# A change to a kernel

A Trainium2 kernel in raw Bass. Each change is traced through the code before it is run; then its result is given, and at the end why.

## The inputs

From the reference program:

~~~python
kernel_name = 'mk_cond_seq_d2_seqx_r2_6e005e'
~~~

The reference program's inputs, by name, type and shape:

~~~text
x: float32 [2, 2048, 512]
cond_1024: float32 [2, 512]
mask_BxSxSx11_ik0: int32 [2, 2048, 2048, 11]
L0_cond_Wq: float32 [512, 512]
L0_cond_bq: float32 [512]
L0_cond_Wk: float32 [512, 512]
L0_cond_bk: float32 [512]
L0_cond_Wv: float32 [512, 512]
L0_cond_bv: float32 [512]
L0_cond_Wo: float32 [512, 512]
L0_cond_bo: float32 [512]
L0_cond_Wln1: float32 [512, 1024]
L0_cond_bln1: float32 [1024]
L0_cond_Wln2: float32 [512, 1024]
L0_cond_bln2: float32 [1024]
L0_cond_W1: float32 [512, 2048]
L0_cond_b1: float32 [2048]
L0_cond_W2: float32 [2048, 512]
L0_cond_b2: float32 [512]
L1_cond_W_self: float32 [512, 1024]
L1_cond_b_self: float32 [512]
L1_cond_w_bias: float32 [11]
L1_cond_b_bias: float32 []
L1_cond_Wq: float32 [2, 512, 512]
L1_cond_bq: float32 [2, 512]
L1_cond_Wk: float32 [2, 512, 512]
L1_cond_bk: float32 [2, 512]
L1_cond_Wout: float32 [2, 16, 32, 512]
L1_cond_bout: float32 [2, 512]
~~~

## The kernel

This version passes the check below. Parts that the changes do not touch are left out, as marked.

~~~python
from contextlib import ExitStack
import numpy as np
import concourse.bass as bass
from concourse import mybir
F32 = mybir.dt.float32
F32R = mybir.dt.float32r
I32 = mybir.dt.int32
ALU = mybir.AluOpType
ACT = mybir.ActivationFunctionType
AX = mybir.AxisListType
B, S, D = 2, 2048, 512
H, HD = 16, 32
FF = 4 * D
NK = D // 128
NG, L = 20, 11
NB = B * NG
# ... lines 17 to 24 left out
NT = B * S // 128
NU = B * (H // 4) * NCH
NGRP = 16 * NU
TRI = ((0, 0), (0, 1), (1, 0))
WG = 16 * 2 * NG // 128
# ... lines 30 to 60 left out
        self.bank, self.before = {}, {}
# ... lines 62 to 73 left out
        self.bank[what] = 3 + len(self.uses) % 4
        self.before[what] = self.uses[-4] if len(self.uses) > 3 else None
        self.uses.append(what)
class Front:
# ... lines 78 to 80 left out
        self.ps, self.ident, self.sc1, self.mhalf, self.bst, self.mv, self.ve, self.rstd, self.s_ssv, self.s_mh = shared
# ... lines 82 to 93 left out
    def pool_rstd(self, ci):
        pool, s, c = self.pool, ci % 2, self.first + ci
        pool.wait_ge(self.s_aggr, NK * (c + 1))
        pool.tensor_scalar(self.ve[:, s, :], self.mv[:, s, :, 1], EPS, None, ALU.add).then_inc(self.s_var, 1)
# ... lines 98 to 100 left out
    def dve_scale(self, ci, ts):
        dve, s = self.dve, ci % 2
        dve.wait_ge(self.s_rstd, self.first + ci + 1)
        for t in ts:
            dve.tensor_scalar(self.xin[:, t, :], self.xin[:, t, :], self.mv[:, s, t, 0:1], self.rstd[:, s, t:t + 1],
                              ALU.subtract, ALU.mult).then_inc(self.s_norm, 1)
# ... lines 107 to 130 left out
def program(nc, a):
# ... lines 132 to 134 left out
    ao_d = nc.dram_tensor("ao_d", [NT, 128, D], F32, kind="Internal").ap()
# ... lines 136 to 143 left out
    with ExitStack() as ctx:
        cursor = [(nc.sbuf_base + 31) // 32 * 32]
        def sem(name):
            return ctx.enter_context(nc.semaphore(name))
        def place(name, shape, at, dt=F32):
            return nc.alloc_sbuf_tensor_at(name, list(shape), dt, offset=at)
        def take(name, shape, dt=F32):
            at = cursor[0]
            cursor[0] += (4 * int(np.prod(shape[1:])) + 31) // 32 * 32
            return place(name, shape, at, dt)
        ps = ctx.enter_context(nc.psum_tensor("ps", [128, 8, 512], F32))
# ... lines 155 to 162 left out
        s_ident, s_mh, s_ssp, s_ssv = sem("s_ident"), sem("s_mh"), sem("s_ssp"), sem("s_ssv")
        s_wln = [sem(f"s_wln{i}") for i in range(4)]
        s_sml = [sem(f"s_sml{i}") for i in range(2)]
        s_wh, s_wlo = sem("s_wh"), sem("s_wlo")
        fsems = [sem(n) for n in ("s_x", "s_stats", "s_aggr", "s_var", "s_rstd", "s_norm", "s_turn", "s_hf", "s_hi", "s_lo")]
# ... lines 168 to 191 left out
        s_cz = sem("s_cz")
        s_sst = sem("s_sst")
        s_wt = [sem(f"s_wt{j}") for j in range(4)]
        s_bias = sem("s_bias")
        s_pad = sem("s_pad")
        s_kd = [sem(f"s_kd{i}") for i in range(2)]
        s_qd = [sem(f"s_qd{i}") for i in range(4)]
        s_md, s_mm, s_mr, s_nm, s_nt, s_nh = (sem(n) for n in ("s_md", "s_mm", "s_mr", "s_nm", "s_nt", "s_nh"))
        s_qst = [sem(f"s_qst{i}") for i in range(8)]
        s_vst = [sem(f"s_vst{i}") for i in range(4)]
        s_qm, s_qh, s_ql, s_vm, s_vev = (sem(n) for n in ("s_qm", "s_qh", "s_ql", "s_vm", "s_vev"))
# ... lines 203 to 214 left out
        s_vq = [sem(f"s_vq{i}") for i in range(4)]
        s_ao = sem("s_ao")
        s_dma = [sem(f"s_dma{i}") for i in range(2)]
        (s_sc, s_exp, s_pv, s_add, s_end, s_accs, s_accv, s_rec, s_an, s_on, s_wo) = (
            sem(n) for n in ("s_sc", "s_exp", "s_pv", "s_add", "s_end", "s_accs", "s_accv", "s_rec", "s_an", "s_on",
# ... lines 220 to 224 left out
        def pe_ss_row(i, half):
            pe.wait_ge(s_cz, 2)
# ... lines 227 to 232 left out
        def act_ss_row(i):
            act.wait_ge(s_ssp, 3 * i + 1)
            act.activation(ssT[:, 0, :], ps[:, 7, :], ACT.Copy).then_inc(s_sst, 1)
# ... lines 236 to 244 left out
        def dve_cond():
            dve.memset(cond4[:, :, :], 0.0).then_inc(s_cz, 1)
            dve.wait_ge(s_cz, 1)
            dve.wait_ge(s_sml[0], 32)
            dve.tensor_copy(cond4[:, :, 0:B], condT[:, :, :]).then_inc(s_cz, 1)
        def dve_ss_add(i):
# ... lines 251 to 253 left out
            dve.tensor_reduce(both, parts[:, :, 0:B, :], AX.X, ALU.add).then_inc(s_ssv, 1)
            dve.wait_ge(s_sml[i], 32 - 16 * i)
            dve.wait_ge(s_ssv, 3 * i + 1)
            dve.tensor_tensor(both, both, bln[:, i, :].unsqueeze(2).to_broadcast([128, 2 * NK, B]),
                              ALU.add).then_inc(s_ssv, 1)
            dve.wait_ge(s_ssv, 3 * i + 2)
            dve.tensor_scalar(sc1[:, i, 0, :, :], sc1[:, i, 0, :, :], 1.0, None, ALU.add).then_inc(s_ssv, 1)
# ... lines 261 to 419 left out
        def act_split(n, dst, src, landed, count):
            act.wait_ge(landed, count)
            act.activation(dst, src, ACT.Copy).then_inc(s_wh, 1)
# ... lines 423 to 457 left out
        def dve_qkv():
# ... lines 459 to 475 left out
            for ci in range(NC8):
                if ci == 1:
                    dve_ss_row(1)
                for j in range(12):
# ... lines 480 to 495 left out
                    if j < 8:
# ... lines 497 to 502 left out
                        dve.scalar_tensor_tensor(
                            out=st[:, r1, :], in0=ps[:, bank, :], scalar=bqk[:, j // 4, j % 4:j % 4 + 1],
                            in1=st[:, r1 - 1, :].bitcast(F32), op0=ALU.add, op1=ALU.subtract).then_inc(s_ql, 1)
                    else:
# ... lines 507 to 510 left out
                        dve.tensor_tensor(vst[:, t, :], ps[:, bank, :], bvB[:, :], ALU.add).then_inc(s_vev, 1)
        def pool_qkv():
# ... lines 513 to 519 left out
            for ci in range(NC8 - 1):
                fa.pool_rstd(ci + 1)
                if ci == 1:
                    pool.wait_ge(s_ssv, 6)
                    pool.wait_ge(s_ssp, 6)
                    pool.dma_start(ksb[0][96:128, :, :].bitcast(F32).rearrange("p h (c n) -> p (h c) n", n=CH),
                                   pad[96:128, :].unsqueeze(1).to_broadcast([32, 16, CH])).then_inc(s_pad, 16)
                    pool.dma_start(qsb[96:128, :, :, :].bitcast(F32).rearrange("p s h n -> p (s h) n"),
                                   pad[96:128, :].unsqueeze(1).to_broadcast([32, 12, CH])).then_inc(s_pad, 16)
# ... lines 529 to 695 left out
        def act_values(v):
# ... lines 697 to 699 left out
            act.activation(accv[:, v % 2, :], ps[:, 7, :], ACT.Copy).then_inc(s_accv, 1)
# ... lines 701 to 719 left out
        def dve_add(kt):
# ... lines 721 to 725 left out
            dve.tensor_tensor(accumulator(v, 0), accumulator(v, 0), pt[:, exp_slot(16 * v + kt), :, :],
                              ALU.add).then_inc(s_add, 1)
# ... lines 728 to 757 left out
        def pool_values(v):
            pool.wait_ge(s_rec, 4 * v + 4)
            pool.wait_ge(s_accv, v + 1)
            pool.tensor_tensor(accs[:, v % 2, :], accv[:, v % 2, :], accs[:, v % 2, :], ALU.mult).then_inc(s_an, 1)
        def pool_attention():
# ... lines 763 to 766 left out
            for g in range(NGRP):
                v, kt = divmod(g, 16)
                for d in range(2):
                    if kt in dma_tiles(v, d):
# ... lines 771 to 775 left out
                        pool.dma_start(accumulator(v, 1 + d), pt[:, exp_slot(g), :, :],
                                       accum_op=ALU.add).then_inc(s_dma[d], 16)
                if v < NU - 1 and kt in ADD_POOL:
# ... lines 779 to 783 left out
                    pool.tensor_tensor(accumulator(v, 0), accumulator(v, 0), pt[:, exp_slot(g), :, :],
                                       ALU.add).then_inc(s_add, 1)
                if v < NU - 1 and kt == 15:
                    pool.wait_ge(s_dma[1], dma_count(v, 1, dma_tiles(v, 1)[-1]))
                    pool.wait_ge(s_add, add_count(v, 15))
                    pool.tensor_tensor(accumulator(v, 0), accumulator(v, 0), accumulator(v, 2), ALU.add).then_inc(s_add, 1)
# ... lines 790 to 858 left out
        s_a3 = [sem(f"s_a3{i}") for i in range(3)]
        s_a8 = s_a3 + s_vq + [s_kd[0]]
        n_a8 = [0, 0, 0] + 4 * [B * H // 4] + [3 * B * H // 4]
        s_x3 = [sem(f"s_x3{i}") for i in range(5)]
        s_x2 = [sem(f"s_x2{i}") for i in range(5)]
        s_oh, s_ol, s_om, s_ob, s_oo = (sem(n) for n in ("s_oh", "s_ol", "s_om", "s_ob", "s_oo"))
# ... lines 865 to 913 left out
        def sp_out():
# ... lines 915 to 917 left out
            for t in range(NT):
                if t + 2 < NT:
                    sp_load_residual(t + 2)
                if t and t + 7 < NT:
# ... lines 922 to 955 left out
        def pe_out():
            for t in range(1, NT):
                pe_out_tile(t)
        def act_out_turn(t):
# ... lines 960 to 964 left out
            act.activation(aT[:, t % 4, 0, :], ao_slot(t), ACT.Copy).then_inc(s_oh, 1)
        def act_out():
            act_out_turn(2)
            for t in range(NT):
                if t + 3 < NT:
# ... lines 970 to 978 left out
        def dve_out():
            dve_out_turn(2)
            for t in range(NT):
                if t + 3 < NT:
# ... lines 983 to 985 left out
                dve.tensor_tensor(x2[:, t % 5, :], ps[:, (1, 2, 0)[t % 3], :], x2[:, t % 5, :], ALU.add).then_inc(s_oo, 1)
# ... lines 987 to 998 left out
        def pool_out():
            pool.wait_ge(s_bias, 64)
            for t in range(NT):
# ... lines 1002 to 1006 left out
                pool.tensor_tensor(x2[:, t % 5, :], x2[:, t % 5, :], boB[:, :], ALU.add).then_inc(s_ob, 1)
        def out_over(eng):
            eng.wait_ge(s_om, NT)
            eng.wait_ge(s_oo, NT)
# ... lines 1011 to 1013 left out
            for j in range(5):
                eng.wait_ge(s_x2[j], 16 * ((NT - 1 - j) // 5 + 1))
# ... lines 1016 to 1020 left out
        s_f1, s_g, s_gh, s_gl, s_f2, s_rb, s_ro = (sem(n) for n in (
# ... lines 1022 to 1044 left out
        rows = early("rows", 128, B, D + 640, dt=F32R)
# ... lines 1046 to 1051 left out
        kvr = early("kvr", 128, 2, B, NK, 4, 2, NG)
        khT = early("khT", 128, 2, NK, NB)
        khb = early("khb", 128, 2, B, NK, 4 * NG)
# ... lines 1055 to 1057 left out
        s_cw_o1, s_small, s_x40, s_rz = sem("s_cw_o1"), sem("s_small"), sem("s_x40"), sem("s_rz")
        (s_xT, s_xTc, s_nz, s_nzm, s_nzb, s_prep, s_qt, s_qtc, s_kvm, s_kv, s_rowm, s_rhi,
         s_rlo, s_khm, s_kh, s_wwm, s_wwa, s_wwd, s_ggm, s_ggh, s_ggl, s_vwm, s_vw, s_wvh, s_wvl) = (
            sem(n) for n in ("s_xT", "s_xTc", "s_nz", "s_nzm", "s_nzb", "s_prep",
                             "s_qt", "s_qtc", "s_kvm", "s_kv", "s_rowm", "s_rhi", "s_rlo", "s_khm", "s_kh", "s_wwm",
                             "s_wwa", "s_wwd", "s_ggm", "s_ggh", "s_ggl", "s_vwm", "s_vw", "s_wvh", "s_wvl"))
# ... lines 1064 to 1099 left out
        def pe_graph_start(f):
# ... lines 1101 to 1106 left out
            elif f == 2:
                pe.wait_ge(s_nz, 2)
                pe.matmul(ps[:, 7, 0:NB], nz40[:, 1:2].to_broadcast([NB, 128]), ident[0:NB, 0:NB],
# ... lines 1110 to 1136 left out
            elif f == 9:
                pe.wait_ge(s_rlo, 1)
                pe_kh(0, 7)
        def pe_ff():
            pe.wait_ge(s_accs, NU)
            pe_ff1(0)
            for q in range(NQ):
                if q == 0:
                    pe.wait_ge(s_oo, NT)
# ... lines 1146 to 1153 left out
        def act_rows(i, bank, w):
            act.wait_ge(s_rowm, i + 1)
            if i:
                act.wait_ge(s_rlo, 3 * i)
            act.activation(rt[:, 0, 0:w].bitcast(F32R), ps[0:4, bank, 0:w], ACT.Copy).then_inc(s_rhi, 1)
        def act_graph_start(f):
            if f == 1:
                act.wait_ge(s_xT, 1)
                act.activation(xT40.rearrange("p k n -> p (k n)"), ps[:, 6, 0:NK * NB], ACT.Copy).then_inc(s_xTc, 1)
            elif f in (7, 8):
                act_rows(f - 7, 14 - f, D)
        def act_ff():
            act.wait_ge(s_ol, NT)
# ... lines 1167 to 1197 left out
        def dve_rows(i, b, bank, c0, w):
            hi, lo = rt[:, 0, 0:w], rt[:, 1, 0:w]
            dve.wait_ge(s_rhi, i + 1)
            dve.tensor_tensor(lo, ps[0:4, bank, 0:w], hi, ALU.subtract).then_inc(s_rlo, 1)
            dve.wait_ge(s_rlo, 3 * i + 1)
            dve.tensor_scalar(lo, lo, sel[:, 1:2], None, ALU.mult).then_inc(s_rlo, 1)
            dve.wait_ge(s_rlo, 3 * i + 2)
            dve.wait_ge(s_rz, 1)
            dve.scalar_tensor_tensor(out=rows[0:4, b, c0:c0 + w], in0=hi, scalar=sel[:, 0:1], in1=lo, op0=ALU.mult,
                                     op1=ALU.add).then_inc(s_rlo, 1)
        def dve_kh(d, bank):
            dve.wait_ge(s_khm, d + 1)
            dve.tensor_tensor(khT[:, d, :, :], ps[:, bank, 0:NK * NB].rearrange("p (k n) -> p k n", n=NB),
                              colb[:, 3 + d, :].unsqueeze(2).to_broadcast([128, NK, NB]), ALU.add).then_inc(s_kht, 1)
            khT4 = khT[:, d, :, :].rearrange("p k (b n) -> p k b n", b=B)
            dve.wait_ge(s_kht, d + 1)
            for b in range(B):
                dve.tensor_tensor(
                    khb[:, d, b, :, :].rearrange("p g (h n) -> p g h n", n=NG),
                    khT4[:, :, b, :].unsqueeze(2).to_broadcast([128, NK, 4, NG]),
                    m4.unsqueeze(1).unsqueeze(3).to_broadcast([128, NK, 4, NG]), ALU.mult).then_inc(s_kh, 1)
        s_kht = sem("s_kht")
        def dve_graph_start(f):
            if f == 1:
                dve.wait_ge(s_x40, 32)
                dve.tensor_reduce(nz40[:, 0:1], x40[0:NB, :], AX.X, ALU.add).then_inc(s_nz, 1)
# ... lines 1224 to 1228 left out
            elif f == 6:
# ... lines 1230 to 1233 left out
                dve.tensor_tensor(
                    kvt.rearrange("p k (b n) -> p k b n", b=B),
                    nzb.rearrange("p (b n) -> p b n", b=B).unsqueeze(1).to_broadcast([128, NK, B, NG]),
                    qtT.unsqueeze(3).to_broadcast([128, NK, B, NG]), ALU.mult).then_inc(s_kv, 1)
                dve.wait_ge(s_kv, 1)
                dve.wait_ge(s_small, 16 * NSMALL)
                dve.tensor_tensor(kvt, kvt, colb[:, 0, :].unsqueeze(2).to_broadcast([128, NK, NB]),
                                  ALU.add).then_inc(s_kv, 1)
                dve.wait_ge(s_kv, 2)
                dve.wait_ge(s_kvm, 1)
                dve.tensor_tensor(kvT, kvt, ps[:, 6, 0:NK * NB].rearrange("p (k n) -> p k n", n=NB),
                                  ALU.add).then_inc(s_kv, 1)
# ... lines 1246 to 1249 left out
        def dve_ff():
            out_over(dve)
            dve_gelu(0)
            for q in range(NQ):
# ... lines 1254 to 1267 left out
                if f == NF - 1:
                    for t in range(4):
                        dve.wait_ge(s_f2, 4 * q + t + 1)
                        dve.wait_ge(s_rb, 4 * ci + t + 1)
                        dve.tensor_tensor(res[:, t, :], ps[:, t, :], res[:, t, :], ALU.add).then_inc(s_ro, 1)
                if ci == LAST:
                    dve_graph_start(f)
        def pool_graph_start(f):
            if f == 1:
                pool.memset(rows.rearrange("p b n -> p (b n)").bitcast(F32), 0.0).then_inc(s_rz, 1)
# ... lines 1278 to 1280 left out
            elif f == 2:
                pool.wait_ge(s_small, 16 * NSMALL)
                pool.tensor_copy(lc[:, :, :, 0:2], condT2.rearrange("p k b -> p b k").unsqueeze(3)
                                 .to_broadcast([128, B, NK, 2])).then_inc(s_prep, 1)
                pool.tensor_copy(lb[:, :, :, 2:4], colb[:, 1:3, :].unsqueeze(3)
                                 .to_broadcast([128, 2, NK, 2])).then_inc(s_prep, 1)
            elif f == 6:
# ... lines 1288 to 1290 left out
                for b in range(B):
                    for d in range(2):
                        pool.tensor_copy(kvr[:, d, b, :, :, d, :], kvT4[:, :, b, :].unsqueeze(2)
                                         .to_broadcast([128, NK, 4, NG])).then_inc(s_prep, 1)
                pool.wait_ge(s_f2, 4 * (NF * LAST + 8))
                wl = wn[:, :, D:D + 8].rearrange("p k (b n) -> p k b n", b=B)
                pool.tensor_copy(wl[:, :, :, 0:2], qtT.unsqueeze(3).to_broadcast([128, NK, B, 2])).then_inc(s_prep, 1)
                for b in range(B):
                    pool.tensor_copy(wl[:, :, b, 2:4], colb[:, 0, :].unsqueeze(2)
                                     .to_broadcast([128, NK, 2])).then_inc(s_prep, 1)
        def pool_ff():
            out_over(pool)
            pool.wait_ge(s_bias, 96)
            for ci in range(NC8):
                for t in range(4):
                    pool.wait_ge(s_rd[t], 16 * (n_rd[t] + ci + 1))
                    pool.tensor_tensor(res[:, t, :], res[:, t, :], b2B[:, :], ALU.add).then_inc(s_rb, 1)
# ... lines 1308 to 1328 left out
        def sp_graph_start(f):
            if f == 0:
# ... lines 1331 to 1334 left out
                for b in range(B):
                    sp.dma_start(x40[NG * b:NG * b + NG, :], x3_d[S * b:S * b + NG, :]).then_inc(s_x40, 16)
                for dst, src in ((condT2, a["condT"].rearrange("(k p) b -> p k b", p=128)),
# ... lines 1338 to 1341 left out
                                 (onb, a["c_on"]), (wbB[:, 0:11], row("wb", 11)), (wbB[:, 11:12], row("bb", 1))):
# ... lines 1343 to 1358 left out
                        rows0 = CH * ci + 128 * t
                        if ci:
                            sp.wait_ge(s_rs[t], 16 * (n_rs + ci))
                        sp.dma_start(res[:, t, :], x2_d[rows0:rows0 + 128, :]).then_inc(s_rd[t], 16)
                if f == 2 and ci + 1 < NC8:
                    sp.wait_ge(fb.s_turn, NK * (fb.first + ci + 1))
                    sp_load_x2(ci + 1)
                if f == NF - 1:
                    for t in range(4):
                        rows0 = CH * ci + 128 * t
                        sp.wait_ge(s_ro, 4 * ci + t + 1)
                        sp.dma_start(x3_d[rows0:rows0 + 128, :], res[:, t, :]).then_inc(s_rs[t], 16)
                if ci == LAST:
                    sp_graph_weights(f)
                    sp_graph_start(f)
        def ff_over(eng):
            eng.wait_ge(s_f1, NQ)
            eng.wait_ge(s_f2, 4 * NQ)
            eng.wait_ge(s_ro, 4 * NC8)
        held = (after_w + 31) // 32 * 32 + 28672
        wvp = place("wvp", [128, 2, NK, D], held, F32R)
        vw = place("vw", [128, B, WG, 128], held + 16384)
        after_vw = held + 16384 + 4 * B * WG * 128
        gg = place("gg", [128, B, 2, NK, 640], at2 + 24576, F32R)
        WB = ((5, 6), (7, 0), (1, 2), (3, 4))
        def pe_ww(d, g):
            n = NK * d + g
            if n == 0:
                pe.wait_ge(s_cw_q0, n_cw)
                pe.wait_ge(s_cw_nat, n_cw)
                pe.wait_ge(s_prep, 12)
                pe.wait_ge(s_rlo, 6)
            elif n == 1:
                pe.wait_ge(s_kh, 2)
                pe.wait_ge(s_ro, 4 * NC8)
            elif n == 3:
                pe.wait_ge(s_kht, 2)
            elif n == NK:
                pe.wait_ge(s_cw_q1, n_cw)
            for half in range(2):
                if n >= 4:
                    pe.wait_ge((s_wwa, s_wwd)[half], (n - 3, 2 * (n - 3))[half])
                for k in range(NK):
                    m = pe.matmul(ps[:, WB[n % 4][half], 0:260], wqT[d][:, k, 128 * g:128 * g + 128],
                                  wn[:, k, 260 * half:260 * half + 260], start=(k == 0), stop=(k == 3))
                m.then_inc(s_wwm, 1)
        def pe_gg(d, kv_):
            n = NK * d + kv_
            pe.wait_ge(s_wwa, max(4 * d + 4, min(5 + n, 8)))
            pe.wait_ge(s_wwd, 2 * max(4 * d + 4, min(5 + n, 8)))
            pe.wait_ge(s_kh, 2 * d + 2)
            if n >= 4:
                pe.wait_ge(s_ggl, 2 * (n - 4) + 2)
            for half in range(2):
                p2 = ps[:, WB[n % 4][half], 0:320].rearrange("p (b c) -> p b c", b=B)
                for i in range(2):
                    g = 2 * half + i
                    m = pe.matmul(p2[:, :, 80 * i:80 * i + 80], ww[d][:, g, 128 * kv_:128 * kv_ + 128], khb[:, d, :, g, :],
                                  start=True, stop=True)
                m.then_inc(s_ggm, 1)
        def pe_vw(b):
            pe.wait_ge(s_ggl, 14)
            pe.wait_ge(s_prep, 9)
            pe.wait_ge(s_cw_o0, n_cw)
            pe.wait_ge(s_cw_o1, 16)
            for q in range(WG):
                if q == 4:
                    pe.wait_ge(s_rlo, 9 + 3 * b)
                to = ps[:, 1 + b, 128 * q:128 * q + 128] if q < 4 else ps[:, 5 + b, 0:128]
                for d in range(2):
                    for k in range(NK):
                        keys = kvr[:, d, b, k, :, :, :].rearrange("p h e n -> p (h e n)")
                        m = pe.matmul(to, keys[:, 8 * q:8 * q + 128], woT[d][:, k, 96 * q:96 * q + 128],
                                      start=(d == 0 and k == 0), stop=(d == 1 and k == 3))
            m.then_inc(s_vwm, 1)
        def pe_rows(n):
            d, b = divmod(n, B)
            bank = (5, 6, 3, 4)[n]
            pe.wait_ge(s_ggl, 16)
            for g in range(NK):
# ... lines 1439 to 1444 stand in the diff
            for d in range(2):
                for g in range(NK):
                    pe_ww(d, g)
            for d in range(2):
                for kv_ in range(NK):
                    pe_gg(d, kv_)
            for n in range(4):
                pe_rows(n)
            pe_vw(0)
# ... lines 1454 to 1459 stand in the diff
                d, g = divmod(n, NK)
                act.wait_ge(s_wwm, 2 * n + 1)
                act.activation(ww[d][:, g, 0:260], ps[:, WB[n % 4][0], 0:260], ACT.Copy).then_inc(s_wwa, 1)
                if n == 3:
                    ff_over(act)
                    act.wait_ge(s_cw_wv, n_cw)
                    act.activation(wvp[:, 0, :, :], wvT, ACT.Copy).then_inc(s_wvh, 1)
            for n in range(8):
                d, kv_ = divmod(n, NK)
                for half in range(2):
                    c0 = 320 * d + 160 * half
                    act.wait_ge(s_ggm, 2 * n + half + 1)
                    act.activation(gg[:, :, 0, kv_, c0:c0 + 160],
                                   ps[:, WB[n % 4][half], 0:320].rearrange("p (b c) -> p b c", b=B),
                                   ACT.Copy).then_inc(s_ggh, 1)
            for n in range(4):
                act_rows(2 + n, (5, 6, 3, 4)[n], 320)
            act.wait_ge(s_wvl, 1)
            weights_read(act)
# ... lines 1479 to 1484 stand in the diff
            dve.wait_ge(s_prep, 5)
            for n in range(8):
                d, g = divmod(n, NK)
                bank = WB[n % 4][1]
                dve.wait_ge(s_wwm, 2 * n + 2)
                dve.tensor_copy(ww[d][:, g, 260:512], ps[:, bank, 0:252]).then_inc(s_wwd, 1)
                dve.tensor_tensor(lqw[:, d, g, :, :], ps[:, bank, 252:260].rearrange("p (b n) -> p b n", b=B),
                                  lb[:, d, g, :].unsqueeze(1).to_broadcast([128, B, 4]), ALU.add).then_inc(s_wwd, 1)
                if n == 3:
                    dve.wait_ge(s_wvh, 1)
                    dve.tensor_tensor(wvp[:, 1, :, :], wvT, wvp[:, 0, :, :].bitcast(F32), ALU.subtract).then_inc(s_wvl, 1)
            for n in range(8):
                d, kv_ = divmod(n, NK)
                for half in range(2):
                    c0 = 320 * d + 160 * half
                    dve.wait_ge(s_ggh, 2 * n + half + 1)
                    dve.tensor_tensor(gg[:, :, 1, kv_, c0:c0 + 160],
                                      ps[:, WB[n % 4][half], 0:320].rearrange("p (b c) -> p b c", b=B),
                                      gg[:, :, 0, kv_, c0:c0 + 160].bitcast(F32), ALU.subtract).then_inc(s_ggl, 1)
            for n in range(4):
                dve_rows(2 + n, n % 2, (5, 6, 3, 4)[n], D + 320 * (n // 2), 320)
            weights_read(dve)
            dve_zero(0)
            dve_edges(0)
            dve_turn_x(0)
            for b in range(B):
                dve.wait_ge(s_vwm, b + 1)
                for bank, q0, nq in ((1 + b, 0, 4), (5 + b, 4, 1)):
                    dve.tensor_tensor(vw[:, b, q0:q0 + nq, :].rearrange("p q (h e) -> p (q h) e", e=32),
                                      ps[:, bank, 0:128 * nq].rearrange("p (h e) -> p h e", e=32),
                                      bm[:, 4 * q0:4 * (q0 + nq)].unsqueeze(2).to_broadcast([128, 4 * nq, 32]),
                                      ALU.mult).then_inc(s_vw, 1)
        NX = 5
        at3 = at1 + 16384
        def whole(name, *shape, at, dt=F32):
            return place(name, [128, *shape], at, dt)[(slice(None),) * (1 + len(shape))]
        xt, ot, xp = (whole("xt", NX, D, at=at3), whole("ot", 3, D, at=at3 + 10240),
                      whole("xp", 2, 2, D, at=at3 + 16384, dt=F32R))
        af, aw = whole("af", 2, 640, at=at3 + 24576), whole("aw", 40 * L, at=at3 + 29696)
        ex, junk = whole("ex", 2, 640, at=at1 + 8192), whole("junk", D, at=at1 + 13312)
        wT = whole("wT", 2, WG, 128, at=at1)
        cursor[0] = after_vw
        ad = take("ad", [128, 3, 40 * L], I32)
        deg = take("cnt", [128, 40])
        ms = take("ms", [128, 40])
        vb = take("vb", [128, 40])
        c2 = take("c2", [128, 2, 40])
        mx = take("mx", [128, 2, 32])
        sm = take("sm", [128, 2, 32])
        rc = take("rc", [128, 2, 32])
# ... lines 1535 to 1540 stand in the diff
        (s_nz1, s_zs, s_nzv, s_tx, s_xh, s_xl, s_tz, s_zT, s_edge, s_score, s_self, s_af, s_mx, s_sub, s_ex, s_sm,
         s_rc, s_w, s_tw, s_wT, s_hd, s_out) = (
            sem(n) for n in ("s_nz1", "s_zs", "s_nzv", "s_tx", "s_xh", "s_xl", "s_tz", "s_zT", "s_edge", "s_score",
                             "s_self", "s_af", "s_mx", "s_sub", "s_ex", "s_sm", "s_rc", "s_w", "s_tw", "s_wT", "s_hd",
                             "s_out"))
        def weights_read(eng):
            eng.wait_ge(s_wwm, 16)
            for t in range(4):
                eng.wait_ge(s_rs[t], 16 * (n_rs + NC8))
        def sp_graph_load(t):
            i, j = t % NX, t % 3
            if t >= NX:
                sp.wait_ge(s_out, t - NX + 1)
            sp.dma_start(xt[:, i, :], x3_d[128 * t:128 * t + 128, :]).then_inc(s_xt[i], 16)
            if t >= 3:
                sp.wait_ge(s_edge, 5 * (t - 3) + 2)
            sp.dma_start(ad[:, j, :], a["adj"][128 * t:128 * t + 128, :]).then_inc(s_ad[j], 16)
        def sp_graph():
            ff_over(sp)
            weights_read(sp)
            for t in range(3):
                sp_graph_load(t)
            for t in range(-1, NT):
                if t + 4 < NT:
                    sp_graph_load(t + 4)
                if t >= 0:
                    sp.wait_ge(s_out, t + 1)
                    sp.dma_start(out_d[128 * t:128 * t + 128, :], ot[:, t % 3, :]).then_inc(s_st[t % 3], 16)
            for i in range(3):
                sp.wait_ge(s_st[i], 16 * (n_st[i] + (NT - 1 - i) // 3 + 1))
        def pe_turn_x(t):
            pe.wait_ge(s_xt[t % NX], 16 * (n_xt[t % NX] + t // NX + 1))
            if t:
                pe.wait_ge(s_xl, t)
            else:
                pe.wait_ge(s_ggl, 16)
            for k in range(NK):
                m = pe.transpose(ps[:, 0, 128 * k:128 * k + 128], xt[:, t % NX, 128 * k:128 * k + 128], ident[:, :])
            m.then_inc(s_tx, 1)
        def pe_turn_nz(t):
# ... lines 1581 to 1586 stand in the diff
            pe.wait_ge(s_xl, t + 1)
            if t:
                pe.wait_ge(s_af, 2 * t)
            else:
                pe.wait_ge(s_vw, 4)
# ... lines 1592 to 1619 stand in the diff
                for q in range(3 - i):
                    c0 = 128 * (3 * i + q)
                    m = pe.transpose(ps[:, 5 + i, 128 * q:128 * q + 128], ex[:, t % 2, c0:c0 + 128], ident[:, :])
                m.then_inc(s_tw, 1)
        def pe_heads(t):
            b, j = t // (NT // B), t % 2
            for q in range(WG):
                if q % 3 == 0:
                    pe.wait_ge(s_wT, 2 * t + q // 3 + 1)
                m = pe.matmul(ps[:, 3 + j, 96 * q:96 * q + 128], wT[:, j, q, :], vw[:, b, q, :],
                              start=False, stop=(q == WG - 1), skip_group_check=True)
            m.then_inc(s_hd, 1)
        def pe_graph():
            pe_turn_x(1)
            pe_turn_nz(1)
            for t in range(-1, NT):
                if t + 1 < NT:
                    pe_score(t + 1)
                if t >= 0:
                    pe_turn_w(t)
                if 0 <= t and t + 2 < NT:
                    pe_turn_x(t + 2)
                if t + 1 < NT:
                    pe_self(t + 1)
                if 0 <= t and t + 2 < NT:
# ... lines 1645 to 1650 stand in the diff
            if t:
                act.wait_ge(s_zs, t)
            if t >= 2:
                act.wait_ge(s_nzv, t - 1)
            act.activation(junk, xt[:, t % NX, :], ACT.Copy, accum_out=tsum[:, j:j + 1]).then_inc(s_zs, 1)
        def act_turn_x(t):
            act.wait_ge(s_tx, t + 1)
            if t >= 2:
                act.wait_ge(s_self, t - 1)
            act.activation(xp[:, t % 2, 0, :], ps[:, 0, :], ACT.Copy).then_inc(s_xh, 1)
        def act_turn_nz(t):
            act.wait_ge(s_tz, t + 1)
            if t >= 2:
                act.wait_ge(s_self, t - 1)
            act.activation(nzT[0:4, t % 2, :], ps[0:4, 7, 0:128], ACT.Copy).then_inc(s_zT, 1)
        def act_turn_w(t):
            for i in range(2):
                nq = 3 - i
                act.wait_ge(s_tw, 2 * t + i + 1)
                if t >= 2:
                    act.wait_ge(s_hd, t - 1)
                act.activation(wT[:, t % 2, 3 * i:3 * i + nq, :],
                               ps[:, 5 + i, 0:128 * nq].rearrange("p (q n) -> p q n", n=128), ACT.Copy).then_inc(s_wT, 1)
        def act_graph():
            act_zero(1)
            act_turn_x(1)
            act_turn_nz(1)
            for t in range(-1, NT):
                if t >= 0:
                    act_turn_w(t)
                if 0 <= t and t + 2 < NT:
                    act_zero(t + 2)
                    act_turn_x(t + 2)
                if t + 1 < NT:
                    act.wait_ge(s_sub, t + 2)
                    if t >= 1:
                        act.wait_ge(s_tw, 2 * t)
# ... lines 1688 to 1699 stand in the diff
            dve.wait_ge(s_xh, t + 1)
            dve.tensor_tensor(xp[:, t % 2, 1, :], ps[:, 0, :], xp[:, t % 2, 0, :].bitcast(F32),
                              ALU.subtract).then_inc(s_xl, 1)
        def dve_edges(t):
            av = ad[:, t % 3, :].rearrange("p (m l) -> p m l", l=L)
            awv = aw.rearrange("p (m l) -> p m l", l=L)
            dve.wait_ge(s_ad[t % 3], 16 * (n_ad[t % 3] + t // 3 + 1))
            if t:
                dve.wait_ge(s_edge, 5 * t)
            dve.tensor_reduce(deg[:, :], av, AX.X, ALU.add).then_inc(s_edge, 1)
            dve.tensor_tensor(awv, av, wbB[:, 0:11].unsqueeze(1).to_broadcast([128, 40, L]), ALU.mult).then_inc(s_edge, 1)
            dve.wait_ge(s_edge, 5 * t + 1)
            dve.tensor_scalar(ms[:, :], deg[:, :], 0.0, -NEG, ALU.is_le, ALU.mult).then_inc(s_edge, 1)
            dve.wait_ge(s_edge, 5 * t + 2)
# ... lines 1714 to 1720 stand in the diff
            return v.rearrange("p (g m) -> p g m", m=NG)
        def dve_soft1(t):
# ... lines 1723 to 1735 stand in the diff
            dve.tensor_reduce(mx[:, j, :], groups(af[:, j, :]), AX.X, ALU.max).then_inc(s_mx, 1)
        def dve_soft2(t):
            j = t % 2
            dve.wait_ge(s_ex, t + 1)
            dve.tensor_reduce(sm[:, j, :], groups(ex[:, j, :]), AX.X, ALU.add).then_inc(s_sm, 1)
            dve.wait_ge(s_sm, t + 1)
            if t >= 2:
                dve.wait_ge(s_w, t - 1)
            dve.reciprocal(rc[:, j, :], sm[:, j, :]).then_inc(s_rc, 1)
        def dve_graph_out(t):
            dve.wait_ge(s_hd, t + 1)
            if t >= 3:
                dve.wait_ge(s_st[t % 3], 16 * (n_st[t % 3] + t // 3))
            dve.scalar_tensor_tensor(out=ot[:, t % 3, :], in0=ps[:, 3 + t % 2, :], scalar=0.0, in1=xt[:, t % NX, :],
                                     op0=ALU.max, op1=ALU.add).then_inc(s_out, 1)
        def dve_graph():
            dve_zero(1)
            dve_edges(1)
            dve_turn_x(1)
            for t in range(-1, NT):
                if t + 1 < NT:
                    dve_soft1(t + 1)
                if 0 <= t and t + 2 < NT:
                    dve_zero(t + 2)
                    dve_turn_x(t + 2)
                    dve_edges(t + 2)
                if t + 1 < NT:
# ... lines 1763 to 1783 stand in the diff
        pe_ff()
        pe_graph_shared()
        pe_graph()
        act_qkv()
        act_attention()
        act_out()
        act_ff()
        act_graph_shared()
        act_graph()
        dve_qkv()
        dve_attention()
        dve_out()
        dve_ff()
        dve_graph_shared()
        dve_graph()
        pool_qkv()
        pool_attention()
        pool_out()
        pool_ff()
        pool_graph()
        sp_qkv()
        sp_attention()
        sp_out()
        sp_ff()
        sp_graph()
def lay_out(i):
    g = {k: np.asarray(v) for k, v in i.items()}
    mask = g["mask_BxSxSx11_ik0"]
    adj = np.stack([mask[:, :, :NG, :], mask[:, :NG, :, :].transpose(0, 2, 1, 3)], axis=2)
    bm = np.zeros((128, 4 * WG), np.float32)
    for q in range(WG):
        for p in range(128):
            bm[p, 4 * q + (128 * q + p) // (2 * NG) - 3 * q] = 1.0
    m4 = np.zeros((128, 4), np.float32)
    for j in range(4):
        m4[32 * j:32 * j + 32, j] = SCALE
    c = np.ascontiguousarray
    def col(v):
        return c(v.reshape(-1, 128).T)
    return {
        "x": g["x"], "condT": c(g["cond_1024"].T),
        "adj": c(adj.reshape(B * S, 2 * NG * L)),
        "Wq": g["L0_cond_Wq"], "bqc": col(g["L0_cond_bq"]), "Wk": g["L0_cond_Wk"], "bkc": col(g["L0_cond_bk"]),
        "Wv": g["L0_cond_Wv"], "bv": g["L0_cond_bv"], "Wo": g["L0_cond_Wo"], "bo": g["L0_cond_bo"],
        "Wln1": g["L0_cond_Wln1"], "bln1c": col(g["L0_cond_bln1"]), "Wln2": g["L0_cond_Wln2"],
        "bln2c": col(g["L0_cond_bln2"]), "W1": g["L0_cond_W1"], "b1c": col(g["L0_cond_b1"]),
        "W2": g["L0_cond_W2"], "b2": g["L0_cond_b2"],
        "Ws": g["L1_cond_W_self"], "WsT": c(g["L1_cond_W_self"].T), "bs": g["L1_cond_b_self"], "bsc": col(g["L1_cond_b_self"]),
        "wb": g["L1_cond_w_bias"], "bb": c(g["L1_cond_b_bias"].reshape(1)),
        "gWqT": c(g["L1_cond_Wq"].transpose(0, 2, 1)), "gbqc": np.stack([col(v) for v in g["L1_cond_bq"]]),
        "gWkT": c(g["L1_cond_Wk"].transpose(0, 2, 1)), "gbkc": np.stack([col(v) for v in g["L1_cond_bk"]]),
        "gWoT": c(g["L1_cond_Wout"].reshape(2, D, D).transpose(0, 2, 1)), "gbo": g["L1_cond_bout"],
        "c_ident": np.eye(128, dtype=np.float32), "c_bm": bm, "c_m4": m4,
        "c_sel": np.array([[1, 0], [0, 1], [1, 0], [0, 1]], np.float32),
        "c_on": np.tile(np.array([0, 0, 1, 1], np.float32), (3, 1)),
    }
def kernel(**inputs):
    import concourse.bacc as bacc
    from concourse.bass_utils import run_bass_kernel_spmd
    arrays = lay_out(inputs)
    nc = bacc.Bacc("TRN2", target_bir_lowering=False, num_devices=1)
    aps = {n: nc.dram_tensor("in_" + n, v.shape, mybir.dt.from_np(v.dtype), kind="ExternalInput").ap()
           for n, v in arrays.items()}
    aps["out"] = nc.dram_tensor("out_0", (B, S, D), F32, kind="ExternalOutput").ap()
    program(nc, aps)
    r = run_bass_kernel_spmd(nc, [{"in_" + n: v for n, v in arrays.items()}], core_ids=[0])
    return r.results[0]["out_0"]
~~~

## The check

Each version is built for the chip and then run in the instruction-level simulator with its race detector on. The run must end, and the outputs must be finite and agree with the reference within bounds. A version can fail by a data race, a semaphore race, a deadlock, NaN or inf, wrong values, a read of memory that it has not written, or a refusal by the build. The simulator fills memory that was never written with NaN and refuses most reads of bytes that still belong to an earlier tile.

## Change 1, to the kernel above

~~~diff
--- before.py
+++ after.py
@@ -1439,6 +1439,25 @@
                 m = pe.matmul(ps[0:4, bank, 80 * g:80 * g + 80], lqw[:, d, g, b, :], khb[:, d, b, g, :],
                               start=True, stop=True)
             m.then_inc(s_rowm, 1)
+        def row_bank(n):
+            return ps[:, (3, 4, 5, 6)[n] if n < 4 else 7, 128:448]
+        def pe_score_row(n):
+            b, i, d = n // 4, n // 2 % 2, n % 2
+            if n == 0:
+                pe.wait_ge(s_rlo, 18)
+                pe.wait_ge(s_nz1, 6)
+                pe.wait_ge(s_vw, 4)
+            if n >= 4:
+                pe.wait_ge(s_zT, n + 3)
+            if n >= 5:
+                pe.wait_ge(s_sr, n)
+            pe.matmul(row_bank(n), bsel[:, i, :], rows[:, b, D + 320 * d:D + 320 * d + 320],
+                      start=True, stop=True).then_inc(s_srm, 1)
+        def act_score_row(n):
+            b, i, d = n // 4, n // 2 % 2, n % 2
+            act.wait_ge(s_srm, n_srm + n + 1)
+            act.activation(srow[:, b, i, :].rearrange("p (h d m) -> p h d m", d=2, m=NG)[:, :, d, :],
+                           row_bank(n).rearrange("p (h m) -> p h m", m=NG), ACT.Copy).then_inc(s_sr, 1)
         def pe_graph_shared():
             pe.wait_ge(s_g, NQ)
             pe_kh(1, 4)
@@ -1454,6 +1473,8 @@
             pe_turn_x(0)
             pe_turn_nz(0)
             pe_vw(1)
+            for n in range(4):
+                pe_score_row(n)
         def act_graph_shared():
             act.wait_ge(s_f1, NQ)
             for n in range(8):
@@ -1479,6 +1500,8 @@
             act_zero(0)
             act_turn_x(0)
             act_turn_nz(0)
+            for n in range(4):
+                act_score_row(n)
         def dve_graph_shared():
             ff_over(dve)
             dve_kh(1, 4)
@@ -1535,6 +1558,11 @@
         tsum = take("tsum", [128, 2])
         nzt = take("nzt", [128, 2, 4])
         nzT = take("nzT", [128, 2, 128], F32R)
+        bsel = take("bsel", [128, 2, 128], F32R)
+        bb = take("bb", [128, 2, 640])
+        srow = take("srow", [128, B, 2, 640])
+        s_bb, s_sr = sem("s_bb"), sem("s_sr")
+        s_srm, n_srm = s_cz, 2
         s_xt, n_xt = s_x3, [(NT - 1 - i) // 5 + 1 for i in range(5)]
         s_ad, n_ad = s_a3, [(NT - 1 - i) // 8 + 1 for i in range(3)]
         s_st, n_st = s_x2, [(NT - 1 - i) // 5 + 1 for i in range(5)]
@@ -1581,6 +1609,8 @@
             pe.wait_ge(s_nzv, t + 1)
             if t:
                 pe.wait_ge(s_zT, t)
+            if 7 <= t < 11:
+                pe.wait_ge(s_sr, t - 2)
             pe.transpose(ps[0:4, 7, 0:128], nzt[:, t % 2, :], ident[:, :]).then_inc(s_tz, 1)
         def pe_score(t):
             b, j = t // (NT // B), t % 2
@@ -1592,28 +1622,29 @@
             for i, (x, y) in enumerate(TRI):
                 for k in range(NK):
                     for d in range(2):
-                        pe.matmul(ps[:, 1 + d, 0:320], xp[:, j, x, 128 * k:128 * k + 128],
-                                  gg[:, b, y, k, 320 * d:320 * d + 320], start=(i == 0 and k == 0), stop=False)
-            pe.wait_ge(s_zT, t + 1)
-            if t == 0:
-                pe.wait_ge(s_rlo, 18)
-            for d in range(2):
-                pe.matmul(ps[:, 1 + d, 0:320], nzT[:, j, :], rows[:, b, D + 320 * d:D + 320 * d + 320],
-                          start=False, stop=True).then_inc(s_score, 1)
+                        m = pe.matmul(ps[:, 1 + d, 0:320], xp[:, j, x, 128 * k:128 * k + 128],
+                                      gg[:, b, y, k, 320 * d:320 * d + 320], start=(i == 0 and k == 0),
+                                      stop=(i == 2 and k == NK - 1))
+                        if i == 2 and k == NK - 1:
+                            m.then_inc(s_score, 1)
         def pe_self(t):
             b, j = t // (NT // B), t % 2
             if t >= 2:
                 pe.wait_ge(s_out, t - 1)
             elif t == 0:
                 pe.wait_ge(s_wvl, 1)
+                pe.wait_ge(s_sr, 2)
             for i, (x, y) in enumerate(TRI):
                 for k in range(NK):
                     pe.matmul(ps[:, 3 + j, :], xp[:, j, x, 128 * k:128 * k + 128], wvp[:, y, k, :],
                               start=(i == 0 and k == 0), stop=False, skip_group_check=True)
+            pe.wait_ge(s_zT, t + 1)
             pe.matmul(ps[:, 3 + j, :], nzT[:, j, :], rows[:, b, 0:D], start=False, stop=False,
                       skip_group_check=True).then_inc(s_self, 1)
         def pe_turn_w(t):
             pe.wait_ge(s_w, t + 1)
+            if t == 0:
+                pe.wait_ge(s_sr, 4)
             for i in range(2):
                 if t:
                     pe.wait_ge(s_wT, 2 * (t - 1) + i + 1)
@@ -1645,6 +1676,8 @@
                     pe_turn_nz(t + 2)
                 if t >= 0:
                     pe_heads(t)
+                if 4 <= t < 8:
+                    pe_score_row(t)
         def act_zero(t):
             j = t % 2
             act.wait_ge(s_xt[t % NX], 16 * (n_xt[t % NX] + t // NX + 1))
@@ -1688,12 +1721,15 @@
                     act.activation(ex[:, (t + 1) % 2, :], af[:, (t + 1) % 2, :], ACT.Exp).then_inc(s_ex, 1)
                 if 0 <= t and t + 2 < NT:
                     act_turn_nz(t + 2)
+                if 4 <= t < 8:
+                    act_score_row(t)
         def dve_zero(t):
             j = t % 2
             dve.wait_ge(s_zs, t + 1)
             dve.wait_ge(s_nz1, 2)
             if t >= 2:
                 dve.wait_ge(s_tz, t - 1)
+                dve.wait_ge(s_bb, 3 * (t - 1))
             dve.tensor_scalar(nzt[:, j, 0:2], tsum[:, j:j + 1].to_broadcast([128, 2]), 0.0, None,
                               ALU.not_equal).then_inc(s_nzv, 1)
         def dve_turn_x(t):
@@ -1714,7 +1750,7 @@
             dve.tensor_reduce(vb[:, :], awv, AX.X, ALU.add).then_inc(s_edge, 1)
             dve.wait_ge(s_edge, 5 * t + 4)
             if t >= 2:
-                dve.wait_ge(s_af, 2 * (t - 1))
+                dve.wait_ge(s_bb, 3 * (t - 1))
             dve.scalar_tensor_tensor(out=c2[:, t % 2, :], in0=vb[:, :], scalar=wbB[:, 11:12], in1=ms[:, :],
                                      op0=ALU.add, op1=ALU.add).then_inc(s_edge, 1)
         def groups(v):
@@ -1723,13 +1759,13 @@
             j = t % 2
             a4 = af[:, j, :].rearrange("p (h d m) -> p h d m", d=2, m=NG)
             dve.wait_ge(s_score, 2 * t + 2)
-            dve.wait_ge(s_edge, 5 * t + 5)
+            dve.wait_ge(s_bb, 3 * t + 3)
+            b4 = bb[:, j, :].rearrange("p (h d m) -> p h d m", d=2, m=NG)
             if t >= 2:
                 dve.wait_ge(s_ex, t - 1)
             for d in range(2):
                 dve.tensor_tensor(a4[:, :, d, :], ps[:, 1 + d, 0:320].rearrange("p (h m) -> p h m", m=NG),
-                                  c2[:, j, 20 * d:20 * d + 20].unsqueeze(1).to_broadcast([128, H, NG]),
-                                  ALU.add).then_inc(s_af, 1)
+                                  b4[:, :, d, :], ALU.add).then_inc(s_af, 1)
             dve.wait_ge(s_af, 2 * t + 2)
             if t >= 2:
                 dve.wait_ge(s_sub, t - 1)
@@ -1763,21 +1799,48 @@
                     dve_soft2(t + 1)
                 if t >= 0:
                     dve_graph_out(t)
+        def pool_rows(t):
+            b, j = t // (NT // B), t % 2
+            pool.wait_ge(s_nzv, t + 1)
+            pool.wait_ge(s_sr, 4 * b + 4)
+            if t >= 2:
+                pool.wait_ge(s_af, 2 * (t - 1))
+            pool.tensor_scalar(bb[:, j, :], srow[:, b, 0, :], nzt[:, j, 0:1], None, ALU.mult).then_inc(s_bb, 1)
+            pool.wait_ge(s_bb, 3 * t + 1)
+            pool.tensor_tensor(bb[:, j, :], bb[:, j, :], srow[:, b, 1, :], ALU.add).then_inc(s_bb, 1)
+        def pool_edges(t):
+            bh = bb[:, t % 2, :].rearrange("p (h n) -> p h n", n=2 * NG)
+            pool.wait_ge(s_edge, 5 * t + 5)
+            pool.wait_ge(s_bb, 3 * t + 2)
+            pool.tensor_tensor(bh, bh, c2[:, t % 2, :].unsqueeze(1).to_broadcast([128, H, 2 * NG]),
+                               ALU.add).then_inc(s_bb, 1)
         def pool_graph():
             ff_over(pool)
             weights_read(pool)
             pool.memset(nzT[:, :, :].rearrange("p t n -> p (t n)").bitcast(F32), 0.0).then_inc(s_nz1, 1)
             pool.memset(nzt[:, :, :], 1.0).then_inc(s_nz1, 1)
+            pool.memset(bsel[:, :, :].bitcast(F32), 0.0).then_inc(s_nz1, 1)
+            pool.wait_ge(s_nz1, 3)
+            pool.memset(bsel[0:4, 1, :].bitcast(F32), 1.0).then_inc(s_nz1, 1)
+            pool.wait_ge(s_nz1, 4)
+            pool.memset(bsel[0:2, 1, :].bitcast(F32), 0.0).then_inc(s_nz1, 1)
+            pool.memset(bsel[0:2, 0, :].bitcast(F32), 1.0).then_inc(s_nz1, 1)
             pool.wait_ge(s_wvl, 1)
+            pool_rows(0)
+            pool_edges(0)
             for t in range(NT):
                 j = t % 2
                 a3, e3 = groups(af[:, j, :]), groups(ex[:, j, :])
                 pool.wait_ge(s_mx, t + 1)
                 pool.tensor_tensor(a3, a3, mx[:, j, :].unsqueeze(2).to_broadcast([128, 32, NG]),
                                    ALU.subtract).then_inc(s_sub, 1)
+                if t + 1 < NT:
+                    pool_rows(t + 1)
                 pool.wait_ge(s_rc, t + 1)
                 pool.tensor_tensor(e3, e3, rc[:, j, :].unsqueeze(2).to_broadcast([128, 32, NG]),
                                    ALU.mult).then_inc(s_w, 1)
+                if t + 1 < NT:
+                    pool_edges(t + 1)
         pe_qkv()
         pe_attention()
         pe_out()
~~~

### Trace

1. Hunks in order:
 - New `row_bank`, `pe_score_row`, `act_score_row`: banks 3, 4, 5, 6 for n=0..3 and bank 7 for n=4..7, columns 128:448; semaphores `s_srm`, `s_sr`.
 - Four calls at the end of `pe_graph_shared` and of `act_graph_shared`.
 - Takes `bsel`, `bb`, `srow`; new `s_bb`, `s_sr`; `s_srm` is `s_cz` from base 2.
 - `pe_turn_nz` gains `s_sr` waits for t=7..10.
 - `pe_score` loses its nzT/rows matmuls and its `s_zT` and `s_rlo` waits. `pe_self` gains `s_zT` and `s_sr` 2, `pe_turn_w(0)` gains `s_sr` 4.
 - Rows 4..7 are issued in PE and ACT iterations 4..7.
 - `dve_zero`, `dve_edges`, `dve_soft1`: waits on `s_bb`; `bb` replaces `c2` as addend.
 - Pool: `pool_rows`, `pool_edges`, four more memsets.

2. Is the algebra kept? `rows` partitions 0..3 come from `sel` as hi, lo, hi, lo, and `nzt` columns 0:2 hold the flag while 2:4 stay 1.0. The old product was flag·(row0+row1)+(row2+row3). `bsel[:,0]` is 1 on partitions 0:2. `bsel[:,1]` is 1 on 0:4, then 0 on 0:2, hence 1 on 2:4. `pool_rows` forms `srow[b,0]*flag + srow[b,1]`, then `pool_edges` adds `c2`. The 640 layout is (h d m) with m=20; `c2` broadcast over h is [16,40], which matches (d m). Indices: n=0..3 is b=0 with i=n//2, d=n%2; n=4..7 is b=1. The values agree up to rounding order.

3. Who writes `bsel` before it is read? The memset of all of it makes `s_nz1` 3, the next waits for 3, the next two wait for 4, and the total is 6. `pe_score_row(0)` waits for `s_nz1` 6. `dve_zero` still waits for 2; Pool increments come in queue order, so the first two memsets meet it. Pool's start partition is 0 throughout. The matmul takes F32R `bsel` [128,128] and F32R `rows` [128,320], with 320 fp32 inside one bank. `rows` is complete at `s_rlo` 18 (six `dve_rows`, three each), and that wait stands before the first row matmul. It also covers the later `pe_self` reads, so the wait removed from `pe_score` is replaced.

4. Are banks 3..6 free at n=0..3? The last users were `pe_rows` (5, 6, 3, 4), read by ACT and then DVE; `s_rlo` 18 follows both reads. `pe_vw` put columns 0:128 in 5 and 6, read by DVE; `s_vw` reaches 4 (two per b), waited at n=0. The Trainium skill's PSUM page says a start clears the bits of the whole bank but not the data; no open accumulation group remains in those banks. ACT reads each after its own `s_srm` count.

5. The next writers of these banks: `pe_self(0)` starts on bank 3 after `s_sr` 2, covering banks 3 and 4. `pe_self(1)` on bank 4 follows on the same queue. `pe_turn_w(0)` takes banks 5 and 6 after `s_sr` 4. All four row reads are therefore finished before reuse.

6. Bank 7 with both transposes and rows. PE iteration 4 issues `pe_turn_nz(6)`, heads, then row 4, which waits for `s_zT` 7: ACT's read of turn 6 is done. Iteration 5 issues `pe_turn_nz(7)`, waiting for `s_sr` 5: row 4 has been read. Row 5 waits for `s_zT` 8 and `s_sr` 5. Iteration 7: `pe_turn_nz(9)` waits for `s_sr` 7, and row 7 waits for `s_zT` 10. Iteration 8: `pe_turn_nz(10)` waits for `s_sr` 8. From t=11 the queue order carries that wait. Bank 7 has only PE and ACT users here, and each handoff has a count.

7. Could ACT block on these? In iteration 4 ACT does `act_turn_w(4)`, exp, `act_turn_nz(6)`, then `act_score_row(4)`. PE's `pe_heads(4)` needs `s_wT`, already issued by ACT, and row 4 needs `act_turn_nz(6)`, also earlier on ACT. No cycle. In the shared part, row 0 needs `s_vw` 4, from DVE after `dve_turn_x(0)`. That needs `act_turn_x(0)`, which precedes the ACT rows. `s_nz1` 6 precedes Pool's `s_sr` wait. This closes.

8. `s_srm` on `s_cz`: printed increments are DVE's memset and copy, total 2, and the printed waits are for 1 and 2. PE waited for 2 in `pe_ss_row` before it can increment at the end. ACT waits from 3 to 10. One incrementer, in order; the row counts cannot be met by DVE. Left-out uses of `s_cz` are not visible.

9. `s_bb` accounting: three per t, all from Pool. `pool_rows(t)` waits for `s_nzv` t+1 and `s_sr` 4 for t<16, 8 after. It overwrites `bb` slot t%2 after `s_af` 2(t-1), the two adds of t-2. The second op waits for 3t+1, `pool_edges` for 3t+2 and for `s_edge` 5t+5. DVE waits for 3t+3. At t=0 these are 1, 2, 3; at t=16, 49, 50, 51; at t=31, 94, 95, 96.

10. Overwrites of what Pool reads: `dve_zero(t)` rewrites `nzt` slot after `s_bb` 3(t-1), the end of t-2, and still after `s_tz` t-1 for PE. `dve_edges(t)` rewrites `c2` after the same count. The replaced `s_edge` wait in `dve_soft1` guarded only `c2`, which DVE no longer reads there.

11. Does the DVE–Pool loop deadlock? DVE iteration t: `soft1(t+1)`, zero, turn and edges of t+2, `soft2(t+1)`, out(t). `soft1(t+1)` needs `pool_edges(t+1)`, at the end of Pool's trip t, after its `s_rc` t+1 wait. That comes from `soft2(t)`, one DVE iteration earlier. `pool_rows(t+1)` needs `s_nzv` t+2, from `dve_zero(t+1)` in DVE iteration t-1 after `soft1(t)`; that needs `act_zero(t+1)`, which stands before ACT's `s_sub` t+1 wait. First trip: Pool rows(0) and edges(0) need only shared-phase DVE and ACT work, then `soft1(0)`. Middle trip t=15: rows(16) needs `s_sr` 8, reached in ACT iteration 7. Last trip t=31 skips rows and edges. No cycle closes.

12. `pe_self(t+1)` waits for `s_zT` t+2: `act_turn_nz(t+1)`, fed by `pe_turn_nz(t+1)`, both one iteration earlier (or in the prologue). nzT reuse waits for `s_self`, and `pe_self` is now its only reader. `pe_score` puts stop and `s_score` on i=2, k=3 for both d: two increments per tile, as `2 * t + 2` asks. `xp` reuse remains behind `s_self`.

13. Operands: Pool touches SBUF only (`srow`, `nzt`, `bb`, `c2`). DVE's add has one PSUM and one SBUF input. ACT writes [128,16,20] from [128,320]. The scalar is fp32 [128,1].

14. Space: growth is 1024+5120+10240 = 16384 bytes after `nzT`. The base `after_w` and the total, and the semaphore total with two new ones, are left out; nothing printed shows an overflow or overlap.

15. Weighing: no printed line leaves a fault. The riskiest access is the row matmul into bank 7 beside the nz transposes, closed by `pe.wait_ge(s_sr, t - 2)` with `pe.wait_ge(s_zT, n + 3)`. Remaining doubt lies in the unseen placement of the 16 KiB. The forecast is a pass.

Verdict before the run: it passes the check (chance of passing: 82 in 100).

### Result

The version passed the check.

## Why change 1 passed

A near version failed with a data race:

~~~text
PsumBankConflict: PSUM bank conflict (core 0): Activation READ(ps) and the earlier PE WRITE(ps) both use PSUM bank 7, partitions 0-31, and nothing orders them: the earlier instruction is PE instruction #11914 and engine Activation is only synchronized with PE instructions through #11913.
Prior Instruction I-17993 :  PE Matmult out=[dt.float32@ps_set+3712:[[4096, 128], [1, 320]]] in=[dt.float32r@rows_117_set+1664:[[2304, 128], [1, 320]], dt.float32r@bsel_160_set:[[256, 128], [1, 128]]] start_tensor_calc=True stop_tensor_calc=True tile_size=(128, 128) tile_position=(0, 0)  update:S[s_cz]++1
[cut]
~~~

From that version to this one:

~~~diff
--- before.py
+++ after.py
@@ -1448,4 +1448,6 @@
                 pe.wait_ge(s_nz1, 6)
                 pe.wait_ge(s_vw, 4)
+            if n >= 4:
+                pe.wait_ge(s_zT, n + 3)
             if n >= 5:
                 pe.wait_ge(s_sr, n)
@@ -1608,4 +1610,6 @@
             if t:
                 pe.wait_ge(s_zT, t)
+            if 7 <= t < 11:
+                pe.wait_ge(s_sr, t - 2)
             pe.transpose(ps[0:4, 7, 0:128], nzt[:, t % 2, :], ident[:, :]).then_inc(s_tz, 1)
         def pe_score(t):
@@ -1671,8 +1675,8 @@
                 if 0 <= t and t + 2 < NT:
                     pe_turn_nz(t + 2)
+                if t >= 0:
+                    pe_heads(t)
                 if 4 <= t < 8:
                     pe_score_row(t)
-                if t >= 0:
-                    pe_heads(t)
         def act_zero(t):
             j = t % 2
~~~

The riskiest place is bank 7, which rows 4 to 7 share with the nz transposes. In trip 4, PE issues `pe_turn_nz(6)` and later row 4. ACT reads turn 6 after `act.wait_ge(s_tz, t + 1)`, which orders it behind the transpose only. `pe.wait_ge(s_zT, n + 3)` makes row 4 wait for 7, ACT's finished read of turn 6.

The near version lacks that wait. Its message fits row 4: offset 3712 is 7·512+128, `rows` offset 1664 is 1152+512 (b=1, d=0), and `bsel` stands at its start (i=0). ACT was synchronized through #11913, likely the transpose, while #11914 wrote the same bank.

The converse handoff is `pe.wait_ge(s_sr, t - 2)`: turn 7 waits for 5, ACT's read of row 4. A failure without that line alone is not run. The moved `pe_heads(t)` does wait for ACT, but only for `s_wT` from `act_turn_w(t)`, which ACT issues before `act_turn_nz(t + 2)`, so it is not what closes this race.

The rule comes from the message and from the Trainium skill's PSUM page: accesses by two engines to one bank and quadrant need ordering, even at different columns.

On a chip. No chip run of this version is shown, and a pass in the simulator leaves that open.

The trace in hindsight. The forecast was right. Step 6 decided it: it found both bank 7 handoffs, with counts 7 and 5 for row 4 and turn 7, and 10 and 8 for row 7 and turn 10. All recount correctly. Step 14 rested on left-out lines for the SBUF base and the semaphore total; the pass settles that the build accepts the placement. Step 8 left unseen uses of `s_cz` open; the pass shows no semaphore race in the simulator.

To carry over. When new matmuls borrow a PSUM bank from another PE producer, check both handoffs by count: the other engine's read of the old data before the new write, and its read of the new data before the next old-style write, even where the columns differ.
